# A change to a kernel

A Trainium2 kernel in raw Bass. Each change is traced through the code before it is run; then its result is given, and at the end why.

## The inputs

From the reference program:

~~~python
kernel_name = 'mk_adj_preln_d4_adj_r2_d3ab20'
~~~

The reference program's inputs, by name, type and shape:

~~~text
x: float32 [16, 512, 128]
adj: float32 [16, 512, 512]
nodemask: float32 [16, 512]
L0_gnn_W: float32 [128, 4, 32]
L0_gnn_a_src: float32 [4, 32]
L0_gnn_a_dst: float32 [4, 32]
L0_gnn_bias: float32 [128]
L1_gnn_W: float32 [7, 144, 128]
L1_gnn_W_edges: float32 [7, 16]
L1_gnn_b: float32 [512, 128]
L2_gnn_W: float32 [128, 128]
L2_gnn_b: float32 [128]
L3_gnn_gamma: float32 [128]
L3_gnn_beta: float32 [128]
L3_gnn_W_self: float32 [128, 128]
L3_gnn_W_neigh: float32 [128, 128]
~~~

## The kernel

This version passes the check below. Parts that the changes do not touch are left out, as marked.

~~~python
from contextlib import ExitStack
import concourse.bass as bass
from concourse import mybir
fp32 = mybir.dt.float32
bf16 = mybir.dt.bfloat16
ALU = mybir.AluOpType
ACT = mybir.ActivationFunctionType
AX = mybir.AxisListType
GRAPHS, N, F = 16, 512, 128
P = 128
T = N // P
HEADS = 4
# ... lines 13 to 17 left out
PARTS = 3
LN_EPS, DEG_EPS = 1e-5, 1e-8
SLOPE, SHIFT, EDGE = 0.2, 64.0, 0.5
ACT_SET = "natural_log_exp_and_others"
class Graph:
    def __init__(self, off, it=None):
        self.off, self.it, self.par = off, it, off % 2
# ... lines 25 to 29 left out
    def all(self, per):
        return self.th(per, per)
# ... lines 32 to 34 left out
    def has(self, n):
        return self.it is not None or self.off >= n
    def before(self, n):
        return Graph(self.off - n, self.it)
def of_graph(piece):
    return lambda g: None if g is None else piece(g)
def graph_kernel(nc, x, adj, nodemask, w0, a_src, a_dst, bias0, w1, w_edges, b1, w2, b2,
                 gamma, beta, w_self, w_neigh, out):
    ctx = ExitStack()
    with ctx:
        def sb(name, shape, dt=fp32):
            return ctx.enter_context(nc.sbuf_tensor(name, shape, dt))
        def sem(name):
            return ctx.enter_context(nc.semaphore(name))
        ident = sb("ident", [P, P])
# ... lines 50 to 52 left out
        w0c = sb("w0c", [P, F + 2 * HEADS])
        a_bc = sb("a_bc", [P, 2, F])
        wa_tmp = sb("wa_tmp", [P, 2, F])
        bias0_bc = sb("bias0_bc", [P, F])
        b2_bc = sb("b2_bc", [P, F])
        gamma_bc = sb("gamma_bc", [P, F])
        beta_bc = sb("beta_bc", [P, F])
        b1_sb = sb("b1_sb", [P, T, F])
        w1_sb = sb("w1_sb", [P, RELS, F])
        w1_edge = sb("w1_edge", [REL, RELS, F])
        edge_t = sb("edge_t", [REL, RELS])
        c_row = sb("c_row", [1, RELS, F])
        c_left = sb("c_left", [1, RELS * F])
        c_parts = sb("c_parts", [1, PARTS, RELS * F], bf16)
        c_rows = sb("c_rows", [P, RELS * F], bf16)
        ident_b = sb("ident_b", [P, P], bf16)
# ... lines 69 to 76 stand in the diff
        adj_tr = [sb(f"adj_tr{i}", [P, T, N]) for i in range(2)]
        x_in = [sb(f"x_in{i}", [P, T, F]) for i in range(2)]
        x1 = [sb(f"x1_{i}", [P, T, F]) for i in range(2)]
        y_out = sb("y_out", [P, T, F])
        sums = [sb(f"sums{i}", [P, 2, T]) for i in range(2)]
        deg = [sb(f"deg{i}", [P, 3, T]) for i in range(2)]
        zero_deg = [sb(f"zero_deg{i}", [P, 2, T]) for i in range(2)]
        deg_pow = [sb(f"deg_pow{i}", [P, 3, T]) for i in range(2)]
        scales = [sb(f"scales{i}", [P, 4, T]) for i in range(2)]
        sum_left = sb("sum_left", [P, 2, T])
        sum_cols = [sb(f"sum_cols{i}", [P, T, P], bf16) for i in range(2)]
        junk = sb("junk", [P, T, N], bf16)
        xb = [sb(f"xb{i}", [P, T, F]) for i in range(2)]
        st0 = sb("st0", [P, T, 6])
        mv0 = sb("mv0", [P, T, 2])
        ve0 = sb("ve0", [P, T])
# ... lines 93 to 95 left out
        h0t = sb("h0t", [P, N])
        mask = sb("mask", [P, T, N], bf16)
        nmask = sb("nmask", [P, T, N], bf16)
# ... lines 99 to 109 left out
        parts = [sb(f"part{i}", [P, T, HEADS, VAL], bf16) for i in range(PARTS)]
        pos = [sb(f"pos{i}", [P, T, N], bf16) for i in range(2)]
# ... lines 112 to 116 left out
        att = sb("att", [P, T, F])
        xe = sb("xe", [P, T, F])
        xf = sb("xf", [P, T, F])
        stl = sb("stl", [P, T, 6])
        mvl = sb("mvl", [P, T, 2])
        vel = sb("vel", [P, T])
        rstdl = sb("rstdl", [P, T])
        gl = sb("gl", [P, T, F])
        h1 = sb("h1", [P, T, F])
        h1t = sb("h1t", [P, N])
        aht = sb("aht", [P, N])
        atht = sb("atht", [P, N])
        sum_rows = sb("sum_rows", [P, N], bf16)
        x1b = sb("x1b", [P, T, F])
        best = sb("best", [P, T, F])
# ... lines 132 to 140 stand in the diff
        ve4 = sb("ve4", [P, T])
# ... lines 142 to 150 stand in the diff
        lg = sb("lg", [P, T, F])
        sp = sb("sp", [P, T, F])
        early_t = [ctx.enter_context(nc.psum_tensor(f"early_t{i}", [P, N], fp32)) for i in range(2)]
        early_a = ctx.enter_context(nc.psum_tensor("early_a", [P, 2, 512], fp32))
        late_a = [ctx.enter_context(nc.psum_tensor(f"late_a{i}", [P, 2, 512], fp32)) for i in range(2)]
        bank = [late_a[0][:, 0, :], late_a[0][:, 1, :], late_a[1][:, 0, :], late_a[1][:, 1, :]]
        gate_dve = sem("gate_dve")
        s_const = sem("s_const")
        s_adj = [sem(f"s_adj{i}") for i in range(2)]
        s_x = [sem(f"s_x{i}") for i in range(2)]
        s_store = sem("s_store")
        s_pool = sem("s_pool")
# ... lines 163 to 168 stand in the diff
        edges = sem("edges")
        nedges = sem("nedges")
        deg_in = sem("deg_in")
        deg_out = sem("deg_out")
        deg_ok = sem("deg_ok")
        cols_ok = sem("cols_ok")
        xb_ok = sem("xb_ok")
        bn0 = sem("bn0")
        pow0 = sem("pow0")
        cen0 = sem("cen0")
        h0_ok = sem("h0_ok")
        h0t_ps = sem("h0t_ps")
        h0t_sb = sem("h0t_sb")
        proj_ps = sem("proj_ps")
        hv_ok = sem("hv_ok")
# ... lines 184 to 200 left out
        num_ok = sem("num_ok")
        mean_ps = sem("mean_ps")
        end0 = sem("end0")
        bnl = sem("bnl")
        powl = sem("powl")
        cenl = sem("cenl")
        hl = sem("hl")
        sums_ps = sem("sums_ps")
        sums_sb = sem("sums_sb")
        h1t_ps = sem("h1t_ps")
        h1t_sb = sem("h1t_sb")
        hw_ps = sem("hw_ps")
        best_ok = sem("best_ok")
        x1b_ok = sem("x1b_ok")
        x2_ok = sem("x2_ok")
# ... lines 216 to 237 stand in the diff
        y_ok = sem("y_ok")
        CONST_LOADS = 13 + RELS
        block = ctx.enter_context(nc.Block())
        def run_steps(eng, step):
            step(None, None, Graph(0))
            step(None, Graph(0), Graph(1))
            with eng.Fori(0, (GRAPHS - 2) // 2) as it:
                for u in range(2):
                    step(Graph(u, it), Graph(1 + u, it), Graph(2 + u, it))
            step(Graph(GRAPHS - 2), Graph(GRAPHS - 1), None)
            step(Graph(GRAPHS - 1), None, None)
        @block.sync
        def _(sync):
            def load(g):
                if g.has(2):
                    sync.wait_ge(h1t_ps, g.before(2).th(3, 3))
                sync.dma_start(adj_in[g.par][:, :, :], adj[bass.ts(g.number(), 1), :, :].rearrange(
                    "g (t p) m -> p (g t) m", p=P)).then_inc(s_adj[g.par], 16)
# ... lines 256 to 259 left out
                sync.dma_start(x_in[g.par][:, :, :], x[bass.ts(g.number(), 1), :, :].rearrange(
                    "g (t p) f -> p (g t) f", p=P)).then_inc(s_x[g.par], 16)
            def store(g):
                sync.wait_ge(y_ok, g.all(1))
# ... lines 264 to 275 left out
        def _(pool):
            nc.gpsimd.memset(ident[:], 0.0).then_inc(s_pool, 1)
            pool.wait_ge(s_pool, 1)
            nc.gpsimd.affine_select(out=ident[:], in_=ident[:], compare_op=ALU.not_equal, fill=1.0,
                                    base=0, pattern=[[-1, P]], channel_multiplier=1).then_inc(s_pool, 1)
            nc.gpsimd.memset(half_neg[:], -0.5).then_inc(s_pool, 1)
            pool.wait_ge(s_pool, 3)
            @of_graph
            def add_bias(g):
                pool.wait_ge(s_x[g.par], g.loaded())
                if g.has(2):
                    pool.wait_ge(end0, g.before(2).all(7))
                nc.gpsimd.tensor_tensor(xb[g.par][:], x_in[g.par][:], bias0_bc[:].unsqueeze(1).broadcast_to([P, T, F]),
                                        ALU.add).then_inc(xb_ok, 1)
# ... lines 290 to 294 left out
            def degrees(g):
                pool.wait_ge(deg_in, g.all(3))
                nc.gpsimd.tensor_tensor(deg_pow[g.par][:].rearrange("p a t -> p (a t)"),
                                        deg[g.par][:].rearrange("p a t -> p (a t)"),
                                        half_neg[:], ALU.pow).then_inc(deg_out, 1)
            @of_graph
            def values(g):
# ... lines 302 to 305 left out
                for k in range(2):
                    last = nc.gpsimd.tensor_tensor(
                        val[:, :, :, k * GRP:k * GRP + HF],
                        hv[:].rearrange("p t (h f) -> p t h f", h=HEADS),
                        val[:, :, :, k * GRP + HF:k * GRP + GRP].broadcast_to([P, T, HEADS, HF]), ALU.mult)
# ... lines 311 to 318 left out
            def add_b1(g):
# ... lines 320 to 322 left out
                nc.gpsimd.tensor_tensor(x1b[:], x1[g.par][:], b1_sb[:], ALU.add).then_inc(x1b_ok, 1)
# ... lines 324 to 330 left out
                degrees(n)
                rstd(3)(g)
                rstd(1)(n)
            run_steps(nc.gpsimd, step)
        @block.scalar
        def _(act):
            nc.scalar.preload_act_table_set(ACT_SET)
            small = [
                (w0c[:, 0:F], w0.rearrange("d h f -> d (h f)")),
                (a_bc[:, 0, :], a_src.rearrange("h f -> (h f)").partition_broadcast(P)),
                (a_bc[:, 1, :], a_dst.rearrange("h f -> (h f)").partition_broadcast(P)),
                (bias0_bc[:], bias0.partition_broadcast(P)),
                (b2_bc[:], b2.partition_broadcast(P)),
                (gamma_bc[:], gamma.partition_broadcast(P)),
                (beta_bc[:], beta.partition_broadcast(P)),
# ... lines 346 to 352 stand in the diff
            for dst, src in small:
                act.dma_start(dst, src).then_inc(s_const, 16)
            for n, r in enumerate(ORDER):
                act.dma_start(w1_sb[:, n, :], w1[r, 0:F, :]).then_inc(s_const, 16)
            act.dma_start(edge_t[:], w_edges.rearrange("r d -> d r"), allow_slow_non_contiguous=True).then_inc(s_rows, 16)
            act.wait_ge(s_setup, 8)
            for row in range(2 * PARTS + 1):
                lo, hi = ((2, 4), (0, 2), (4, 7))[row // PARTS]
                act.dma_start(c_rows[row * PARTS:(row + 1) * PARTS, lo * F:hi * F],
                              c_parts[0:1, :, lo * F:hi * F]).then_inc(s_rows, 16)
            def scaled(dst, src, scale, func=ACT.Copy):
                for t in range(T):
                    last = nc.scalar.activation(dst[:, t, :], src[:, t, :], func, scale=scale[:, t:t + 1])
                return last
            @of_graph
            def adjacency(g):
                for t in range(T):
                    act.wait_ge(adj_ps, g.th(t + 1, T))
                    if t == 0:
                        if g.has(2):
                            act.wait_ge(g3_ps, g.before(2).all(1))
# ... lines 374 to 377 left out
                    nc.scalar.activation(adj_tr[g.par][:, t, :], early_t[t % 2][:], ACT.Copy,
                                         accum_out=sums[g.par][:, 0, t:t + 1]).then_inc(adj_sb, 1)
            @of_graph
            def row_sums(g):
                act.wait_ge(s_adj[g.par], g.loaded())
                if g.has(1):
                    act.wait_ge(row_sum, g.before(1).all(1))
                for t in range(T):
                    last = nc.scalar.activation(junk[:, t, :], adj_in[g.par][:, t, :], ACT.Copy,
                                                accum_out=sums[g.par][:, 1, t:t + 1])
                last.then_inc(row_sum, 1)
            @of_graph
            def hidden0(g):
# ... lines 391 to 394 left out
                scaled(h0, g0, rstd0).then_inc(h0_ok, 1)
            @of_graph
            def h0_transposed(g):
# ... lines 398 to 400 left out
                nc.scalar.copy(h0t[:], early_t[0][:]).then_inc(h0t_sb, 1)
            @of_graph
            def projected(g):
# ... lines 404 to 408 left out
                nc.scalar.copy(hv[:].rearrange("p (a b) f -> p a b f", a=2),
# ... lines 410 to 418 left out
            def weights(g):
# ... lines 420 to 423 left out
                nc.scalar.activation(val[:, :, :, GRP + HF], s_rel[:], ACT.Exp, bias=shift_c[:, 0:1],
                                     scale=SLOPE).then_inc(b_ok, 1)
# ... lines 426 to 430 left out
            def part_hi(g):
# ... lines 432 to 434 left out
                nc.scalar.copy(parts[0][:], val[:]).then_inc(hi_ok, 1)
            @of_graph
            def part_mid(g):
                act.wait_ge(rest_ok, g.all(1))
                nc.scalar.copy(parts[1][:], rest[:]).then_inc(mid_ok, 1)
            @of_graph
            def sums_across(g):
# ... lines 442 to 444 left out
                nc.scalar.copy(sum_rows[:], bank[3].bitcast(bf16)[:, 0:N]).then_inc(sums_sb, 1)
            @of_graph
            def hidden1(g):
# ... lines 448 to 451 left out
                scaled(h1, gl, rstdl).then_inc(hl, 1)
            def operand(k, dst):
                @of_graph
                def piece(g):
                    act.wait_ge(h1t_ps, g.th(k + 1, 3))
                    nc.scalar.copy(dst[:], bank[k]).then_inc(h1t_sb, 1)
                return piece
            @of_graph
            def hidden2(g):
                act.wait_ge(powl, g.th(2, 3))
                act.wait_ge(cenl, g.th(2, 3))
                if g.has(1):
                    act.wait_ge(h2t_ps, g.before(1).all(1))
                scaled(h2, gl, rstdl).then_inc(hl, 1)
            @of_graph
            def h2_transposed(g):
                act.wait_ge(h2t_ps, g.all(1))
# ... lines 469 to 506 stand in the diff
                nc.scalar.activation(mag[:], pre[:], ACT.Abs).then_inc(soft, 1)
                act.wait_ge(soft, g.th(1, 3))
                nc.scalar.activation(ex[:], mag[:], ACT.Exp, scale=-1.0).then_inc(soft, 1)
                act.wait_ge(soft, g.th(2, 3))
                nc.scalar.activation(lg[:], ex[:], ACT.Ln, bias=1.0).then_inc(soft, 1)
            act.wait_ge(s_setup, 4)
            def step(p, g, n):
                adjacency(n)
                sums_across(g)
                operand(0, h1t)(g)
                hidden0(n)
                h0_transposed(n)
                operand(1, aht)(g)
                projected(n)
                weights(n)
                operand(2, atht)(g)
                no_edges(n)
                part_hi(n)
                part_mid(n)
                softplus(p)
                row_sums(n)
# ... lines 528 to 540 stand in the diff
            V = nc.vector
            V.memset(c_rows[:], 0.0)
            V.memset(shift_c[:], SHIFT)
            V.memset(mean_w[:], 1.0 / N)
            for i in range(2):
                V.memset(sum_cols[i][:, :, 7 * PARTS:P], 0.0)
                last = V.memset(sum_cols[i][:, :, 6 * PARTS:7 * PARTS], 1.0)
            last.then_inc(s_setup, 1)
# ... lines 549 to 555 stand in the diff
            dve.wait_ge(s_setup_pe, 1)
            V.tensor_copy(w2_t[:], early_t[0][:, 0:P])
            V.tensor_copy(mask_t[:].rearrange("p g t -> p (g t)"), early_t[0][:, P:P + GRAPHS * T])
            V.tensor_copy(c_row[:].rearrange("p r f -> p (r f)"),
                          early_a[0:1, :, :].rearrange("p a n -> p (a n)")[:, 0:RELS * F]).then_inc(s_setup, 1)
            dve.wait_ge(s_setup, 3)
            c_flat = c_row[:].rearrange("p r f -> p (r f)")
            V.tensor_copy(c_parts[:, 0, :], c_flat).then_inc(s_setup, 1)
            dve.wait_ge(s_setup, 4)
            V.tensor_tensor(c_left[:], c_flat, c_parts[:, 0, :], ALU.subtract).then_inc(s_setup, 1)
            dve.wait_ge(s_setup, 5)
            V.tensor_copy(c_parts[:, 1, :], c_left[:]).then_inc(s_setup, 1)
            dve.wait_ge(s_setup, 6)
            V.tensor_tensor(c_parts[:, 2, :], c_left[:], c_parts[:, 1, :], ALU.subtract).then_inc(s_setup, 1)
            V.tensor_copy(ident_b[:], ident[:]).then_inc(s_setup, 1)
            def norm(src, g, stats, mv, ve, cen, relu, bn, per, k, cen_sig):
# ... lines 572 to 580 left out
                V.tensor_scalar(ve[:], mv[:, :, 1], LN_EPS, None, ALU.add).then_inc(bn, 1)
                for t in range(T):
                    if relu:
                        last = V.tensor_scalar(cen[:, t, :], src[:, t, :], mv[:, t, 0:1], 0.0,
                                               ALU.subtract, ALU.max)
                    else:
                        last = V.tensor_scalar(cen[:, t, :], src[:, t, :], mv[:, t, 0:1], None,
                                               ALU.subtract)
                last.then_inc(cen_sig, 1)
            @of_graph
            def norm0(g):
                dve.wait_ge(s_x[g.par], g.loaded())
                if g.has(1):
                    dve.wait_ge(h0_ok, g.before(1).all(1))
                norm(x_in[g.par], g, st0, mv0, ve0, g0, True, bn0, 3, 0, cen0)
            @of_graph
            def edge_mask(g):
                dve.wait_ge(adj_sb, g.all(T))
                if g.has(1):
                    dve.wait_ge(nedges, g.before(1).all(1))
                if g.has(1):
                    dve.wait_ge(pos_ok, g.before(1).all(HEADS))
                V.tensor_scalar(mask[:], adj_tr[g.par][:], EDGE, None, ALU.is_gt).then_inc(edges, 1)
            @of_graph
# ... lines 605 to 611 stand in the diff
                V.tensor_scalar(deg[g.par][:, 0, :], sums[g.par][:, 1, :], 1.0, DEG_EPS, ALU.add, ALU.add
                                ).then_inc(deg_in, 1)
                dve.wait_ge(deg_in, g.th(2, 3))
                V.tensor_tensor(deg[g.par][:, 1:3, :], sums[g.par][:], zero_deg[g.par][:], ALU.add
                                ).then_inc(deg_in, 1)
                cols = sum_cols[g.par][:, :, 0:6 * PARTS].rearrange("p t (a i j) -> p a t i j", a=2, i=PARTS)
                thrice = [P, 2, T, PARTS]
                if g.has(2):
                    dve.wait_ge(sums_ps, g.before(2).all(1))
                V.tensor_copy(cols[:, :, :, 0, :], sums[g.par][:].unsqueeze(3).broadcast_to(thrice)).then_inc(cols_ok, 1)
                dve.wait_ge(cols_ok, g.th(1, 4))
                V.tensor_tensor(sum_left[:], sums[g.par][:], cols[:, :, :, 0, 0], ALU.subtract).then_inc(cols_ok, 1)
                dve.wait_ge(cols_ok, g.th(2, 4))
                V.tensor_copy(cols[:, :, :, 1, :], sum_left[:].unsqueeze(3).broadcast_to(thrice)).then_inc(cols_ok, 1)
                dve.wait_ge(cols_ok, g.th(3, 4))
                V.tensor_tensor(cols[:, :, :, 2, :], sum_left[:].unsqueeze(3).broadcast_to(thrice), cols[:, :, :, 1, :],
                                ALU.subtract).then_inc(cols_ok, 1)
            @of_graph
            def scores(g):
# ... lines 631 to 643 left out
                V.tensor_scalar(neg_s[:], sd[:, :, 0, :], -1.0, None, ALU.mult).then_inc(negs_ok, 1)
            @of_graph
            def node_scales(g):
                dve.wait_ge(deg_out, g.all(1))
                sc, dp, zd = scales[g.par], deg_pow[g.par], zero_deg[g.par]
                V.tensor_tensor(sc[:, 0, :], zd[:, 0, :], dp[:, 1, :], ALU.subtract)
                V.tensor_tensor(sc[:, 1, :], dp[:, 2, :], zd[:, 1, :], ALU.subtract)
                V.tensor_tensor(sc[:, 2, :], dp[:, 0, :],
                                mask_t[:, bass.ts(g.number(), 1), :].rearrange("p g t -> p (g t)"), ALU.mult
# ... lines 653 to 658 left out
            def weights(g):
                dve.wait_ge(smax_ps, g.all(1))
                top = early_a[:, 1, 0:HEADS].unsqueeze(1).broadcast_to([P, T, HEADS])
                V.tensor_tensor(s_rel[:], sd[:, :, 0, :], top, ALU.subtract)
                V.tensor_tensor(d_top[:], sd[:, :, 1, :], top, ALU.add).then_inc(rel_ok, 1)
                dve.wait_ge(rel_ok, g.th(1, 2))
                V.tensor_scalar(d_low[:], d_top[:], SLOPE - 1.0, 0.0, ALU.mult, ALU.min).then_inc(rel_ok, 1)
            @of_graph
            def part_rest(g):
# ... lines 668 to 670 left out
                V.tensor_tensor(rest[:], val[:], parts[0][:], ALU.subtract).then_inc(rest_ok, 1)
            @of_graph
            def part_lo(g):
# ... lines 674 to 676 left out
                V.tensor_tensor(parts[2][:], rest[:], parts[1][:], ALU.subtract).then_inc(lo_ok, 1)
            def head(h):
                @of_graph
                def piece(g):
# ... lines 681 to 687 left out
                    for t in range(T):
                        last = V.scalar_tensor_tensor(pos[h % 2][:, t, :], early_t[(h + 1) % 2][:],
                                                      neg_s[:, t, h:h + 1], mask[:, t, :],
                                                      ALU.is_gt, ALU.mult)
                    last.then_inc(pos_ok, 1)
                return piece
            def pair(g, q):
# ... lines 695 to 703 left out
                for a in range(2):
                    last = V.tensor_tensor(low[:, 2 * a:2 * a + 2, :, :], acc[a][:, :, :, GRP:VAL],
                                           a2[:, 2 * a:2 * a + 2, hs].unsqueeze(3).broadcast_to([P, 2, 2, GRP]),
                                           ALU.mult)
                last.then_inc(low_ok, 1)
                dve.wait_ge(low_ok, g.th(q + 1, 2))
                for a in range(2):
                    last = V.tensor_tensor(num[:, 2 * a:2 * a + 2, hs, :], acc[a][:, :, :, 0:GRP],
                                           low[:, 2 * a:2 * a + 2, :, :], ALU.subtract)
                last.then_inc(num_ok, 1)
            @of_graph
            def attention(g):
# ... lines 716 to 719 left out
                V.tensor_tensor(den[:], num[:, :, :, HF], empty[:], ALU.add).then_inc(end0, 1)
                dve.wait_ge(mean_ps, g.all(1))
                V.tensor_tensor(xe[:].rearrange("p t (h f) -> p t h f", h=HEADS),
                                early_t[1][:, 0:F].rearrange("p (h f) -> p h f", h=HEADS).unsqueeze(1).broadcast_to(
                                    [P, T, HEADS, HF]),
                                empty[:].unsqueeze(3).broadcast_to([P, T, HEADS, HF]), ALU.mult).then_inc(end0, 1)
# ... lines 726 to 729 left out
                V.tensor_tensor(xf[:], xe[:], xb[g.par][:], ALU.add).then_inc(end0, 1)
                dve.wait_ge(end0, g.th(4, 7))
                V.tensor_tensor(att[:].rearrange("p t (h f) -> p t h f", h=HEADS), num[:, :, :, 0:HF],
                                rden[:].unsqueeze(3).broadcast_to([P, T, HEADS, HF]), ALU.mult).then_inc(end0, 1)
# ... lines 734 to 736 left out
                V.tensor_tensor(x1[g.par][:], att[:], xf[:], ALU.add).then_inc(end0, 1)
            @of_graph
            def norm1(g):
# ... lines 740 to 742 left out
                norm(x1[g.par], g, stl, mvl, vel, gl, True, bnl, 12, 0, cenl)
            def largest(t):
                @of_graph
                def piece(g):
                    dve.wait_ge(hw_ps, g.th(t + 1, T))
                    V.tensor_reduce(best[:, t, :], late_a[t % 2][:].rearrange("p a n -> p (a n)")[:, 0:RELS * F]
                                    .rearrange("p (r f) -> p f r", f=F), AX.X, ALU.max).then_inc(best_ok, 1)
                return piece
            @of_graph
            def residual1(g):
                dve.wait_ge(best_ok, g.all(T))
                dve.wait_ge(x1b_ok, g.all(1))
                V.tensor_tensor(x2[:], best[:], x1b[:], ALU.add).then_inc(x2_ok, 1)
            @of_graph
            def norm2(g):
                dve.wait_ge(x2_ok, g.all(1))
# ... lines 759 to 771 stand in the diff
            @of_graph
            def norm3(g):
                dve.wait_ge(x3_ok, g.all(1))
                dve.wait_ge(hl, g.th(2, 2))
                norm(x3, g, stl, mvl, vel, gl, True, bnl, 12, 2, cenl)
            @of_graph
            def norm4(g):
                dve.wait_ge(cenl, g.th(3, 3))
                for t in range(T):
                    last = V.bn_stats(stl[:, t, :], gl[:, t, :])
                last.then_inc(bnl, 1)
                dve.wait_ge(bnl, g.th(10, 12))
                dve.sem_inc(gate_dve, 1)
                for t in range(T):
                    last = V.bn_aggr(mv4[:, t, :], stl[:, t, :])
                last.then_inc(bnl, 1)
                dve.wait_ge(bnl, g.th(11, 12))
                V.scalar_tensor_tensor(ve4[:], vel[:], LN_EPS, mv4[:, :, 1], ALU.mult, ALU.add).then_inc(bnl, 1)
                for t in range(T):
                    last = V.scalar_tensor_tensor(xg[:, t, :], gl[:, t, :], mv4[:, t, 0:1], gamma_bc[:],
                                                  ALU.subtract, ALU.mult)
                last.then_inc(xg_ok, 1)
            @of_graph
            def affine(g):
# ... lines 796 to 802 stand in the diff
                                                  ALU.mult, ALU.add)
# ... lines 804 to 816 stand in the diff
                dve.wait_ge(pre_ok, g.all(1))
                V.scalar_tensor_tensor(sp[:], pre[:], 0.0, lg[:], ALU.max, ALU.add).then_inc(sp_ok, 1)
                dve.wait_ge(sp_ok, g.all(1))
                V.tensor_tensor(y_out[:], sp[:], x3[:], ALU.add).then_inc(y_ok, 1)
            def step(p, g, n):
                norm0(n)
                edge_mask(n)
                scores(n)
                head(0)(n)
                top_score(n)
                weights(n)
                head(1)(n)
                largest(0)(g)
                part_rest(n)
                largest(1)(g)
                part_lo(n)
                largest(2)(g)
                largest(3)(g)
                residual1(g)
                norm2(g)
# ... lines 837 to 843 stand in the diff
                residual2(g)
                norm3(g)
                norm4(g)
                affine(g)
                node_scales(n)
                attention(n)
                norm1(n)
                laplace(g)
            run_steps(nc.vector, step)
        @block.tensor
        def _(pe):
            mm, tr = nc.tensor.matmul, nc.tensor.transpose
            pe.wait_ge(s_pool, 2)
            pe.wait_ge(s_const, 16 * CONST_LOADS)
            pe.wait_ge(s_rows, 16)
            tr(early_t[0][:, 0:P], w2_in[:], ident[:])
            tr(early_t[0][:, P:P + GRAPHS * T], mask_in[:], ident[0:GRAPHS * T, 0:GRAPHS * T])
            for n, r in enumerate(ORDER):
                last = mm(early_a[0:1, n // 4, (n % 4) * F:(n % 4 + 1) * F], edge_t[:, r:r + 1], w1_edge[:, r, :],
# ... lines 863 to 866 left out
            def adjacency(g):
                pe.wait_ge(s_adj[g.par], g.loaded())
                for t in range(T):
# ... lines 870 to 877 left out
                    for i in range(T):
                        last = tr(early_t[t % 2][:, i * P:(i + 1) * P], adj_in[g.par][:, i, t * P:(t + 1) * P],
                                  ident[:])
                    last.then_inc(adj_ps, 1)
            @of_graph
            def h0_transposed(g):
                pe.wait_ge(adj_sb, g.th(3, T))
                pe.wait_ge(h0_ok, g.all(1))
                for t in range(T):
                    last = tr(early_t[0][:, t * P:(t + 1) * P], h0[:, t, :], ident[:])
                last.then_inc(h0t_ps, 1)
            @of_graph
            def project(g):
# ... lines 891 to 893 left out
                for t in range(T):
                    last = mm(early_a[:, t // 2, (t % 2) * 136:(t % 2 + 1) * 136], h0t[:, t * P:(t + 1) * P], w0c[:],
                              start=True, stop=True)
                last.then_inc(proj_ps, 1)
            def head(h):
                @of_graph
                def piece(g):
# ... lines 901 to 903 left out
                    if hh == 0:
# ... lines 905 to 910 left out
                        for i in range(T):
                            for t in range(T):
                                for n in range(PARTS):
                                    o = (i % 2) * 2 * VAL
                                    mm(early_a[:, i // 2, o:o + 2 * VAL].rearrange("p (h v) -> p h v", h=2)[:, :, GRP:VAL],
                                       nmask[:, t, i * P:(i + 1) * P], parts[n][:, t, 2 * q:2 * q + 2, GRP:VAL],
                                       start=(i % 2 == 0 and t == 0 and n == 0), stop=False, skip_group_check=True)
                    pe.wait_ge(pos_ok, g.th(h + 1, HEADS))
                    for i in range(T):
                        o = ((i % 2) * 2 + hh) * VAL
                        for t in range(T):
                            for n in range(PARTS):
                                last = mm(early_a[:, i // 2, o:o + VAL], pos[h % 2][:, t, i * P:(i + 1) * P],
                                          parts[n][:, t, h, :], start=False,
                                          stop=(i % 2 == 1 and hh == 1 and t == T - 1 and n == PARTS - 1),
                                          skip_group_check=True)
# ... lines 927 to 934 left out
            def top_rows(g):
                pe.wait_ge(smaxp_ok, g.all(1))
                pe.wait_ge(hv_ok, g.all(1))
                tr(early_a[0:HEADS, 0, 0:P], smax_p[:], ident[:]).then_inc(smaxp_ps, 1)
            @of_graph
            def top_all(g):
                pe.wait_ge(smaxt_ok, g.all(1))
                mm(early_a[:, 1, 0:HEADS], smax_t[:, 0:1].broadcast_to([HEADS, P]), ident[0:HEADS, 0:HEADS],
                   start=True, stop=True).then_inc(smax_ps, 1)
            def spread(g, h):
                if h == 0:
                    pe.wait_ge(adj_sb, g.all(T))
                elif h == 1:
                    pe.wait_ge(h0t_sb, g.all(1))
                else:
                    pe.wait_ge(pos_ok, g.th(h - 1, HEADS))
                for i in range(T):
                    last = tr(early_t[(h + 1) % 2][:, i * P:(i + 1) * P],
                              sd[:, i, 1, h:h + 1].broadcast_to([P, P]), ident[:])
                last.then_inc(dbc_ps, 1)
            @of_graph
            def finish(g):
                pe.wait_ge(pos_ok, g.th(3, HEADS))
                for t in range(T):
                    last = mm(early_t[1][:, 0:F], mean_w[:], hv[:, t, :], start=(t == 0), stop=(t == T - 1))
                last.then_inc(mean_ps, 1)
            @of_graph
# ... lines 962 to 968 stand in the diff
                pe.wait_ge(hl, g.th(1, 2))
                if g.has(1):
                    pe.wait_ge(xnt_sb, g.before(1).all(1))
                for t in range(T):
                    last = tr(bank[0][:, t * P:(t + 1) * P], h1[:, t, :], ident[:])
                last.then_inc(h1t_ps, 1)
                if g.has(1):
                    pe.wait_ge(pre_ok, g.before(1).all(1))
                pe.wait_ge(adj_sb, g.all(T))
                for t in range(T):
                    last = mm(bank[1], h1[:, t, :], adj_tr[g.par][:, t, :], start=(t == 0), stop=(t == T - 1))
                last.then_inc(h1t_ps, 1)
            @of_graph
            def norm1_tr(g):
                for t in range(T):
                    last = mm(bank[2], h1[:, t, :], adj_in[g.par][:, t, :], start=(t == 0), stop=(t == T - 1))
                last.then_inc(h1t_ps, 1)
            @of_graph
            def relations(g):
                pe.wait_ge(s_rows, 16 * 8)
                for t in range(T):
                    if t == 0:
                        pe.wait_ge(h1t_sb, g.th(3, 3))
                        pe.wait_ge(sums_sb, g.all(1))
                    elif t >= 2:
                        pe.wait_ge(best_ok, g.th(t - 1, T))
                    blk = slice(t * P, (t + 1) * P)
                    acc = late_a[t % 2]
                    mm(acc[:, 0, 0:2 * F], aht[:, blk], w1_sb[:, 0:2, :], start=True, stop=False, skip_group_check=True)
                    mm(acc[:, 0, 2 * F:4 * F], atht[:, blk], w1_sb[:, 2:4, :], start=False, stop=False, skip_group_check=True)
                    mm(acc[:, 0, :], sum_rows[:, blk], c_rows[:, 0:4 * F], start=False, stop=True, skip_group_check=True)
                    mm(acc[:, 1, 0:3 * F], h1t[:, blk], w1_sb[:, 4:7, :], start=True, stop=False)
                    mm(acc[:, 1, 0:3 * F], sum_rows[:, blk], c_rows[:, 4 * F:7 * F], start=False, stop=True
                       ).then_inc(hw_ps, 1)
            @of_graph
            def conv(g):
                pe.wait_ge(hl, g.th(2, 2))
                pe.wait_ge(best_ok, g.all(T))
# ... lines 1007 to 1053 stand in the diff
                h0_transposed(n)
                project(n)
                spread01(n)
                top_rows(n)
                norm1_tr(g)
                top_all(n)
                relations(g)
                head(0)(n)
# ... lines 1062 to 1068 stand in the diff
                norm3(g)
                laplace(g)
            run_steps(nc.tensor, step)
_INS = ["x", "adj", "nodemask", "L0_gnn_W", "L0_gnn_a_src", "L0_gnn_a_dst", "L0_gnn_bias", "L1_gnn_W",
        "L1_gnn_W_edges", "L1_gnn_b", "L2_gnn_W", "L2_gnn_b", "L3_gnn_gamma", "L3_gnn_beta",
        "L3_gnn_W_self", "L3_gnn_W_neigh"]
_OUT = ((GRAPHS, N, F), "float32")
def kernel(**inputs):
    import numpy as np
    import concourse.bacc as bacc
    from concourse.bass_utils import run_bass_kernel_spmd as run
    nc = bacc.Bacc("TRN2", target_bir_lowering=False, num_devices=1)
    arrays, args = {}, []
    for name in _INS:
        a = np.ascontiguousarray(inputs[name])
        arrays[f"in_{name}"] = a
# ... lines 1085 to 1089 left out
~~~

## The check

Each version is built for the chip and then run in the instruction-level simulator with its race detector on. The run must end, and the outputs must be finite and agree with the reference within bounds. A version can fail by a data race, a semaphore race, a deadlock, NaN or inf, wrong values, a read of memory that it has not written, or a refusal by the build. The simulator fills memory that was never written with NaN and refuses most reads of bytes that still belong to an earlier tile. The race detector takes semaphore waits and drains, with what follows from them, as order. Queue order serves between TensorE's matmuls and transposes, except in the row-tile case below; on another engine it does not order a compute instruction's write after an earlier compute instruction's read, whatever the distance. It also counts as data races, when nothing orders them, two engines on one PSUM bank and 32-partition quadrant, reads included; two matmuls from different row tiles of one tiling mode into one bank and quadrant; and two Pool instructions in which different Q7 cores both read or both write the same 16 partitions, the cores being counted from each operand's start partition. A wait on an engine's compute instruction covers its earlier compute instructions. Most reads of SBUF or PSUM bytes last written under another tensor's name are refused, padding included.

## Change 1, to the kernel above

~~~diff
--- before.py
+++ after.py
@@ -69,8 +69,11 @@
         w2_in = sb("w2_in", [P, F])
         w2_t = sb("w2_t", [P, F])
         w3_self = sb("w3_self", [P, F])
-        w3_neigh = sb("w3_neigh", [P, F])
-        w3_sum = sb("w3_sum", [P, F])
+        w3_both = sb("w3_both", [P, 2, F])
+        b2_left = sb("b2_left", [P, F])
+        b2_parts = sb("b2_parts", [P, PARTS, F], bf16)
+        b2_rows = sb("b2_rows", [P, F], bf16)
+        ones_b = sb("ones_b", [P, P], bf16)
         mask_in = sb("mask_in", [GRAPHS * T, P])
         mask_t = sb("mask_t", [P, GRAPHS, T])
         adj_in = [sb(f"adj_in{i}", [P, T, N]) for i in range(2)]
@@ -132,9 +135,7 @@
         x2 = sb("x2", [P, T, F])
         h2 = sb("h2", [P, T, F])
         h2t = sb("h2t", [P, N])
-        lin2 = sb("lin2", [P, T, F])
         y2 = sb("y2", [P, T, F])
-        ay2t = sb("ay2t", [P, N])
         r2 = sb("r2", [P, T, F])
         x3 = sb("x3", [P, T, F])
         mv4 = sb("mv4", [P, T, 2])
@@ -142,9 +143,7 @@
         xg = sb("xg", [P, T, F])
         xn = sb("xn", [P, T, F])
         xnt = sb("xnt", [P, N])
-        z3 = sb("z3", [P, T, F])
-        g3t = sb("g3t", [P, N])
-        p2 = sb("p2", [P, T, F])
+        u3 = sb("u3", [P, T, F])
         pre = sb("pre", [P, T, F])
         mag = sb("mag", [P, T, F])
         ex = sb("ex", [P, T, F])
@@ -163,6 +162,7 @@
         s_setup = sem("s_setup")
         s_setup_pe = sem("s_setup_pe")
         s_rows = sem("s_rows")
+        s_b2 = sem("s_b2")
         adj_ps = sem("adj_ps")
         adj_sb = sem("adj_sb")
         row_sum = sem("row_sum")
@@ -216,22 +216,17 @@
         h2t_ps = sem("h2t_ps")
         h2t_sb = sem("h2t_sb")
         lin2_ps = sem("lin2_ps")
-        lin2_ok = sem("lin2_ok")
         y2_ok = sem("y2_ok")
         ay2_ps = sem("ay2_ps")
-        ay2_sb = sem("ay2_sb")
-        back_ps = sem("back_ps")
         r2_ok = sem("r2_ok")
         x3_ok = sem("x3_ok")
         xg_ok = sem("xg_ok")
         xn_ok = sem("xn_ok")
         xnt_ps = sem("xnt_ps")
         xnt_sb = sem("xnt_sb")
-        z3_ok = sem("z3_ok")
+        lap_ps = sem("lap_ps")
+        u3_ok = sem("u3_ok")
         g3_ps = sem("g3_ps")
-        g3_sb = sem("g3_sb")
-        p3_ps = sem("p3_ps")
-        p2_ok = sem("p2_ok")
         pre_ok = sem("pre_ok")
         soft = sem("soft")
         sp_ok = sem("sp_ok")
@@ -346,7 +341,7 @@
                 (b1_sb[:], b1.rearrange("(t p) f -> p t f", p=P)),
                 (w2_in[:], w2),
                 (w3_self[:], w_self),
-                (w3_neigh[:], w_neigh),
+                (w3_both[:, 1, :], w_neigh),
                 (mask_in[:], nodemask.rearrange("g (t p) -> (g t) p", p=P)),
                 (w1_edge[:], w1[:, F:F + REL, :].rearrange("r d o -> d r o")),
             ]
@@ -469,38 +464,26 @@
                 nc.scalar.copy(h2t[:], bank[0]).then_inc(h2t_sb, 1)
             @of_graph
             def conv_in(g):
-                act.wait_ge(lin2_ok, g.all(1))
-                scaled(y2, lin2, deg_pow[g.par][:, 0, :]).then_inc(y2_ok, 1)
-            @of_graph
-            def conv_out(g):
+                act.wait_ge(lin2_ps, g.all(1))
+                scaled(y2, bank[1].rearrange("p (t f) -> p t f", t=T), deg_pow[g.par][:, 0, :]).then_inc(y2_ok, 1)
+            @of_graph
+            def conv_relu(g):
                 act.wait_ge(ay2_ps, g.all(1))
-                nc.scalar.copy(ay2t[:], bank[2]).then_inc(ay2_sb, 1)
-            @of_graph
-            def conv_relu(g):
-                act.wait_ge(back_ps, g.all(1))
                 if g.has(1):
                     act.wait_ge(x3_ok, g.before(1).all(1))
-                scaled(r2, bank[3].rearrange("p (t f) -> p t f", t=T), scales[g.par][:, 2, :],
+                scaled(r2, bank[2].rearrange("p (t f) -> p t f", t=T), scales[g.par][:, 2, :],
                        ACT.Relu).then_inc(r2_ok, 1)
-            @of_graph
-            def laplace_in(g):
-                act.wait_ge(xn_ok, g.all(1))
-                scaled(z3, xn, scales[g.par][:, 1, :]).then_inc(z3_ok, 1)
             @of_graph
             def xn_transposed(g):
                 act.wait_ge(xnt_ps, g.all(1))
                 nc.scalar.copy(xnt[:], bank[0]).then_inc(xnt_sb, 1)
             @of_graph
-            def laplace_out(g):
-                act.wait_ge(g3_ps, g.all(1))
-                nc.scalar.copy(g3t[:], bank[1]).then_inc(g3_sb, 1)
-            @of_graph
-            def laplace_scaled(g):
-                act.wait_ge(p3_ps, g.all(1))
-                if g.has(1):
-                    act.wait_ge(pre_ok, g.before(1).all(1))
-                scaled(p2, bank[3].rearrange("p (t f) -> p t f", t=T), scales[g.par][:, 0, :]
-                       ).then_inc(p2_ok, 1)
+            def laplace_in(g):
+                act.wait_ge(lap_ps, g.all(1))
+                for t in range(T):
+                    last = nc.scalar.activation(u3[:, t, :], late_a[1][:, t // 2, (t % 2) * 2 * F + F:(t % 2 + 1) * 2 * F],
+                                                ACT.Copy, scale=scales[g.par][:, 1, t:t + 1])
+                last.then_inc(u3_ok, 1)
             @of_graph
             def softplus(g):
                 act.wait_ge(pre_ok, g.all(1))
@@ -528,13 +511,10 @@
                 hidden2(g)
                 h2_transposed(g)
                 conv_in(g)
-                conv_out(g)
                 conv_relu(g)
+                xn_transposed(g)
                 laplace_in(g)
-                xn_transposed(g)
-                laplace_out(g)
                 hidden1(n)
-                laplace_scaled(g)
             run_steps(nc.scalar, step)
         @block.vector
         def _(dve):
@@ -549,7 +529,20 @@
             dve.wait_ge(s_const, 16 * CONST_LOADS)
             V.tensor_tensor(wa_tmp[:], a_bc[:], w0c[:, 0:F].unsqueeze(1).broadcast_to([P, 2, F]), ALU.mult
                             ).then_inc(s_setup, 1)
-            V.tensor_tensor(w3_sum[:], w3_self[:], w3_neigh[:], ALU.add)
+            V.tensor_tensor(w3_both[:, 0, :], w3_self[:], w3_both[:, 1, :], ALU.add)
+            V.memset(ones_b[:], 1.0)
+            V.tensor_copy(b2_parts[:, 0, :], b2_bc[:]).then_inc(s_b2, 1)
+            dve.wait_ge(s_b2, 1)
+            V.tensor_tensor(b2_left[:], b2_bc[:], b2_parts[:, 0, :], ALU.subtract).then_inc(s_b2, 1)
+            V.tensor_scalar(b2_rows[:], b2_parts[:, 0, :], ident[:, 0:1], None, ALU.mult).then_inc(s_b2, 1)
+            dve.wait_ge(s_b2, 2)
+            V.tensor_copy(b2_parts[:, 1, :], b2_left[:]).then_inc(s_b2, 1)
+            dve.wait_ge(s_b2, 4)
+            V.tensor_tensor(b2_parts[:, 2, :], b2_left[:], b2_parts[:, 1, :], ALU.subtract).then_inc(s_b2, 1)
+            V.scalar_tensor_tensor(b2_rows[:], b2_parts[:, 1, :], ident[:, 1:2], b2_rows[:], ALU.mult, ALU.add
+                                   ).then_inc(s_b2, 1)
+            dve.wait_ge(s_b2, 6)
+            V.scalar_tensor_tensor(b2_rows[:], b2_parts[:, 2, :], ident[:, 2:3], b2_rows[:], ALU.mult, ALU.add)
             dve.wait_ge(s_setup, 2)
             V.tensor_reduce(w0c[:, F:F + 2 * HEADS], wa_tmp[:].rearrange("p a (h f) -> p (a h) f", h=HEADS),
                             AX.X, ALU.add)
@@ -605,7 +598,7 @@
             def degrees(g):
                 dve.wait_ge(row_sum, g.all(1))
                 if g.has(2):
-                    dve.wait_ge(p3_ps, g.before(2).all(1))
+                    dve.wait_ge(g3_ps, g.before(2).all(1))
                 if g.has(2):
                     dve.wait_ge(deg_ok, g.before(2).all(1))
                 V.tensor_scalar(zero_deg[g.par][:], sums[g.par][:], 0.0, None, ALU.is_equal).then_inc(deg_in, 1)
@@ -759,13 +752,6 @@
                 dve.wait_ge(hl, g.th(1, 2))
                 norm(x2, g, stl, mvl, vel, gl, True, bnl, 12, 1, cenl)
             @of_graph
-            def conv(g):
-                dve.wait_ge(lin2_ps, g.all(1))
-                if g.has(1):
-                    dve.wait_ge(y2_ok, g.before(1).all(1))
-                V.tensor_tensor(lin2[:], bank[1].rearrange("p (t f) -> p t f", t=T),
-                                b2_bc[:].unsqueeze(1).broadcast_to([P, T, F]), ALU.add).then_inc(lin2_ok, 1)
-            @of_graph
             def residual2(g):
                 dve.wait_ge(r2_ok, g.all(1))
                 V.tensor_tensor(x3[:], x2[:], r2[:], ALU.add).then_inc(x3_ok, 1)
@@ -796,7 +782,6 @@
                 dve.wait_ge(powl, g.all(3))
                 dve.wait_ge(xg_ok, g.all(1))
                 if g.has(1):
-                    dve.wait_ge(z3_ok, g.before(1).all(1))
                     dve.wait_ge(xnt_ps, g.before(1).all(1))
                 for t in range(T):
                     last = V.scalar_tensor_tensor(xn[:, t, :], xg[:, t, :], rstdl[:, t:t + 1], beta_bc[:],
@@ -804,13 +789,16 @@
                 last.then_inc(xn_ok, 1)
             @of_graph
             def laplace(g):
-                dve.wait_ge(p2_ok, g.all(1))
+                dve.wait_ge(g3_ps, g.all(1))
                 if g.has(1):
                     dve.wait_ge(s_store, g.before(1).all(16))
                 if g.has(1):
                     dve.wait_ge(soft, g.before(1).all(3))
-                V.tensor_tensor(pre[:], p2[:], bank[2].rearrange("p (t f) -> p t f", t=T), ALU.add
-                                ).then_inc(pre_ok, 1)
+                for t in range(T):
+                    last = V.scalar_tensor_tensor(pre[:, t, :], bank[1][:, t * F:(t + 1) * F], scales[g.par][:, 0, t:t + 1],
+                                                  late_a[1][:, t // 2, (t % 2) * 2 * F:(t % 2) * 2 * F + F],
+                                                  ALU.mult, ALU.add)
+                last.then_inc(pre_ok, 1)
             @of_graph
             def softplus(g):
                 dve.wait_ge(soft, g.all(3))
@@ -837,7 +825,6 @@
                 softplus(p)
                 degrees(n)
                 head(2)(n)
-                conv(g)
                 if n:
                     pair(n, 0)
                 head(3)(n)
@@ -962,7 +949,7 @@
             def norm1(g):
                 pe.wait_ge(cols_ok, g.all(4))
                 if g.has(1):
-                    pe.wait_ge(p2_ok, g.before(1).all(1))
+                    pe.wait_ge(pre_ok, g.before(1).all(1))
                 for t in range(T):
                     last = tr(bank[3].bitcast(bf16)[:, t * P:(t + 1) * P], sum_cols[g.par][:, t, :], ident_b[:])
                 last.then_inc(sums_ps, 1)
@@ -1007,47 +994,42 @@
                 for t in range(T):
                     last = tr(bank[0][:, t * P:(t + 1) * P], h2[:, t, :], ident[:])
                 last.then_inc(h2t_ps, 1)
+                mm(bank[1], ones_b[:], b2_rows[:].unsqueeze(1).broadcast_to([P, T, F]), start=True, stop=False,
+                   skip_group_check=True)
                 pe.wait_ge(h2t_sb, g.all(1))
                 for t in range(T):
-                    last = mm(bank[1][:, t * F:(t + 1) * F], h2t[:, t * P:(t + 1) * P], w2_t[:], start=True, stop=True)
+                    last = mm(bank[1][:, t * F:(t + 1) * F], h2t[:, t * P:(t + 1) * P], w2_t[:], start=False,
+                              stop=(t == T - 1), skip_group_check=True)
                 last.then_inc(lin2_ps, 1)
             @of_graph
             def conv_product(g):
                 pe.wait_ge(y2_ok, g.all(1))
-                for t in range(T):
-                    mm(bank[2], y2[:, t, :], adj_tr[g.par][:, t, :], start=(t == 0), stop=False, skip_group_check=True)
-                for t in range(T):
-                    last = mm(bank[2][:, t * P:(t + 1) * P], y2[:, t, :], ident[:], start=False, stop=(t == T - 1),
-                              skip_group_check=True)
+                for i in range(T):
+                    own = bank[2][:, i * F:(i + 1) * F]
+                    for t in range(T):
+                        mm(own, adj_tr[g.par][:, t, i * P:(i + 1) * P], y2[:, t, :], start=(t == 0), stop=False)
+                    last = mm(own, ident[:], y2[:, i, :], start=False, stop=True)
                 last.then_inc(ay2_ps, 1)
-            @of_graph
-            def back(g):
-                pe.wait_ge(ay2_sb, g.all(1))
-                for t in range(T):
-                    last = tr(bank[3][:, t * P:(t + 1) * P], ay2t[:, t * P:(t + 1) * P], ident[:])
-                last.then_inc(back_ps, 1)
             @of_graph
             def norm3(g):
                 pe.wait_ge(xn_ok, g.all(1))
                 for t in range(T):
                     last = tr(bank[0][:, t * P:(t + 1) * P], xn[:, t, :], ident[:])
                 last.then_inc(xnt_ps, 1)
-                pe.wait_ge(z3_ok, g.all(1))
-                pe.wait_ge(lin2_ok, g.all(1))
-                for t in range(T):
-                    last = mm(bank[1], z3[:, t, :], adj_tr[g.par][:, t, :], start=(t == 0), stop=(t == T - 1))
-                last.then_inc(g3_ps, 1)
             @of_graph
             def laplace(g):
                 pe.wait_ge(xnt_sb, g.all(1))
-                pe.wait_ge(ay2_sb, g.all(1))
-                for t in range(T):
-                    mm(bank[2][:, t * F:(t + 1) * F], xnt[:, t * P:(t + 1) * P], w3_sum[:], start=True, stop=True)
-                pe.wait_ge(g3_sb, g.all(1))
                 pe.wait_ge(r2_ok, g.all(1))
                 for t in range(T):
-                    last = mm(bank[3][:, t * F:(t + 1) * F], g3t[:, t * P:(t + 1) * P], w3_neigh[:], start=True, stop=True)
-                last.then_inc(p3_ps, 1)
+                    last = mm(late_a[1][:, t // 2, (t % 2) * 2 * F:(t % 2 + 1) * 2 * F], xnt[:, t * P:(t + 1) * P],
+                              w3_both[:], start=True, stop=True)
+                last.then_inc(lap_ps, 1)
+                pe.wait_ge(u3_ok, g.all(1))
+                for i in range(T):
+                    for t in range(T):
+                        last = mm(bank[1][:, i * F:(i + 1) * F], adj_tr[g.par][:, t, i * P:(i + 1) * P], u3[:, t, :],
+                                  start=(t == 0), stop=(t == T - 1))
+                last.then_inc(g3_ps, 1)
             def step(p, g, n):
                 adjacency(n)
                 norm1(g)
@@ -1062,7 +1044,6 @@
                 head(1)(n)
                 conv(g)
                 conv_product(g)
-                back(g)
                 head(2)(n)
                 head(3)(n)
                 finish(n)
~~~

### Trace

1. The hunks in order.
- Buffers: `w3_neigh` and `w3_sum` become `w3_both` [P,2,F]. `b2_left`, `b2_parts`, `b2_rows` and `ones_b` are new. `lin2`, `ay2t`, `z3`, `g3t` and `p2` go, and `u3` comes.
- Semaphores: `s_b2`, `lap_ps` and `u3_ok` are new. `lin2_ok`, `ay2_sb`, `back_ps`, `z3_ok`, `g3_sb`, `p3_ps` and `p2_ok` go.
- ACT load list: `w_neigh` lands in `w3_both[:, 1, :]`; the number of loads is unchanged.
- ACT pieces: `conv_in` reads `bank[1]`, `conv_relu` reads `bank[2]`, and `laplace_in` reads `late_a[1]` into `u3`.
- ACT step: order `xn_transposed`, `laplace_in`, `hidden1(n)`.
- DVE setup: `w3_both[:, 0, :]`, `ones_b`, and a three-way bf16 split of b2 placed in rows of `b2_rows` through `ident` columns 0 to 2.
- DVE pieces: `degrees` waits `g3_ps`, `conv` is removed, `affine` loses `z3_ok`, and `laplace` joins `bank[1]` with `late_a[1]`.
- PE: the bias enters through a matmul into `bank[1]`, `conv_product` and `laplace` use the adjacency as stationary operand, and `back` is removed.

2. Load count. `small` holds seven visible entries, then b1, w2_in, w3_self, w3_both, mask_in and w1_edge: 13. With seven `w1` loads that is 20 = `13 + RELS`, so `s_const` reaches 320 and covers `b2_bc`, `w3_self` and `w3_both[:, 1, :]`.

3. The `s_b2` counts. The first copy gives 1. After `wait_ge(s_b2, 1)`, `b2_left` gives 2 and the first `b2_rows` gives 3. After the wait for 2, the mid copy gives 4; the wait for 4 covers both `b2_parts[:, 1, :]` and the first `b2_rows`. The low part gives 5 and the second `b2_rows` 6; the wait for 6 covers both. Every increment comes from DVE in its own order, so read-after-write inside the split is closed by waits.

4. Who orders the `ident` read? The new line is `V.tensor_scalar(b2_rows[:], b2_parts[:, 0, :], ident[:, 0:1], None, ALU.mult)`. The writers of `ident` are Pool's `memset(ident[:], 0.0).then_inc(s_pool, 1)` and `affine_select(...).then_inc(s_pool, 1)`. A DVE reader needs `s_pool >= 2`, or something that follows from it.
The DVE program from its start is fully printed: memsets, `last.then_inc(s_setup, 1)`, `dve.wait_ge(s_const, 320)`, `wa_tmp`, `w3_both`, `ones_b`, then the split. There is no `s_pool` wait. `s_const` is raised only by DMAs that ACT issues after `preload_act_table_set`, and ACT waits on nothing of Pool's before them. `s_b2` is DVE's own.

5. Could a later wait cover it? The passing code also reads `ident` on DVE, in `V.tensor_copy(ident_b[:], ident[:])`, but that follows `dve.wait_ge(s_setup_pe, 1)`. PE runs `pe.wait_ge(s_pool, 2)` before its setup transposes, so that read inherits Pool's order. The new reads stand before `dve.wait_ge(s_setup, 2)`, hence before the `s_setup_pe` wait. The reads of columns 0, 1 and 2 of `ident` are therefore unordered against Pool's `memset` and `affine_select`. The loads may well finish later in time, but time is not order to the detector. This is a data race on every schedule.

6. Operand legality of the new `laplace` on DVE: `scalar_tensor_tensor(pre[:, t, :], bank[1][...], scales..., late_a[1][...])`. `bank[1]` is `late_a[0][:, 1, :]`, in PSUM, and `late_a[1]` is also PSUM. The Trainium skill's PSUM page says a VectorE instruction may take at most one tensor input from PSUM, and that with two the second reads as zeros without an error. The former code copied one side to SBUF as `p2` first. This is a second fault: a builder check may refuse it, and otherwise on the chip the `xn @ w3_sum` term would be lost. The page describes no refusal, and the printed code shows no such check.

7. Bias matmul. `mm(bank[1], ones_b, b2_rows broadcast, start=True)` clears and writes the whole 2 KiB bank: 4 × 128 fp32 columns. The four h2t matmuls with `start=False` then add. `b2_rows` is zero beyond partition 2, so 128 ones sum three parts back to b2. Is `b2_rows` ready for PE? Its last write precedes DVE's last six `s_setup` increments, ACT waits `s_setup >= 8` before the `c_rows` DMAs, and `relations` waits `s_rows` at `16 * 8` before `conv`. Closed.

8. `conv_product`. For block i, `own` is 128 columns of `bank[2]`, and each group finishes before the next `start=True`, so clearing the bits harms nothing. The result [m, f] is the sum over n of adj_tr[n, m]·y2[n, f], plus the identity term: the old product untransposed. `bank[2]`'s old reader is covered by `best_ok` in `conv`.

9. `laplace` on PE, middle graph. t = 0..3 writes halves of banks 2, 2, 3, 3, each 256 columns. `r2_ok` ends ACT's read of `bank[2]`; `best_ok` earlier ended the read of bank 3. ACT takes columns F to 2F, the w_neigh half, after `lap_ps`. Then `u3_ok` releases the adjacency product into `bank[1]`, whose ACT reader finished at `y2_ok`. DVE reads only after `g3_ps`, so no two engines meet in a bank here. Algebraically, scaling rows after the w_neigh product equals scaling before it.

10. Reuse and removed waits. `y2(g)` follows `lin2_ps(g)`, which PE reaches after its earlier reads of `y2`. `u3(g)` follows `lap_ps(g)` in the same way. `norm1` on PE now waits `pre_ok` of the graph before, which covers banks 2 and 3. ACT's `adjacency` waits `g3_ps`, now the last read of `adj_tr`. The cross-engine chain xn, xnt, lap, u3, g3, pre runs forward in each step order, so no cycle appears.

11. Weighing. The `ident` race is shown by printed lines and holds on every schedule, at setup, so it is met first in the run. The two-PSUM-input instruction would come earlier only if the build refuses it, which is not established; without refusal it would give wrong values after the race. The forecast is a data race, with a refusal by the build as the main alternative.

Verdict before the run: it fails with a data race (chance of passing: 3 in 100).

### Result

The version was refused by the build.

~~~text
AssertionError: scalar_tensor_tensor: in0 and in1 cannot both be in PSUM; an instruction reads at most one non-scalar input from PSUM (copy one to SBUF first)
  line 238, in run_steps: step(None, Graph(0), Graph(1))
  line 838, in step: laplace(g)
  line 40, in <lambda>: return lambda g: None if g is None else piece(g)
  line 798, in laplace: last = V.scalar_tensor_tensor(pre[:, t, :], bank[1][:, t * F:(t + 1) * F], scales[g.par][:, 0, t:t + 1],
~~~

## Trying a fix

Step 6 found this: `bank[1]` and `late_a[1]` are the message's `in0` and `in1`, and line 798 is that instruction, met first in the call at line 238. One side must reach SBUF, by ACT, which already reads `late_a[1]`. Steps 4 and 5's `ident` race also needs its wait.

~~~diff
--- before.py
+++ after.py
@@ -145,4 +145,5 @@
         xnt = sb("xnt", [P, N])
         u3 = sb("u3", [P, T, F])
+        own3 = sb("own3", [P, T, F])
         pre = sb("pre", [P, T, F])
         mag = sb("mag", [P, T, F])
@@ -482,4 +483,5 @@
                 act.wait_ge(lap_ps, g.all(1))
                 for t in range(T):
+                    nc.scalar.copy(own3[:, t, :], late_a[1][:, t // 2, (t % 2) * 2 * F:(t % 2) * 2 * F + F])
                     last = nc.scalar.activation(u3[:, t, :], late_a[1][:, t // 2, (t % 2) * 2 * F + F:(t % 2 + 1) * 2 * F],
                                                 ACT.Copy, scale=scales[g.par][:, 1, t:t + 1])
@@ -532,4 +534,5 @@
             V.tensor_tensor(w3_both[:, 0, :], w3_self[:], w3_both[:, 1, :], ALU.add)
             V.memset(ones_b[:], 1.0)
+            dve.wait_ge(s_pool, 2)
             V.tensor_copy(b2_parts[:, 0, :], b2_bc[:]).then_inc(s_b2, 1)
             dve.wait_ge(s_b2, 1)
@@ -797,5 +800,5 @@
                 for t in range(T):
                     last = V.scalar_tensor_tensor(pre[:, t, :], bank[1][:, t * F:(t + 1) * F], scales[g.par][:, 0, t:t + 1],
-                                                  late_a[1][:, t // 2, (t % 2) * 2 * F:(t % 2) * 2 * F + F],
+                                                  own3[:, t, :],
                                                   ALU.mult, ALU.add)
                 last.then_inc(pre_ok, 1)
~~~

DVE's join keeps one PSUM input. ACT's copies precede its last `u3` write, so `u3_ok` and then `g3_ps` cover them. The next graph's copies follow `lap_ps`, which PE reaches after `pre_ok` of the graph before. `s_pool` at 2 orders `ident`, as on PE. `own3` takes 2048 bytes per partition, less than the removed buffers freed. The rest of the rewritten convolution has not yet run, and some waits are left out, so a hidden fault remains possible. Chance of passing: 84 in 100.

The patched version failed with a data race.

~~~text
RaceCondition: Single-core race (core 0)
WRITE(x3) without proper synchronization with prior op READ(x3) which is DVE instruction #2101, but this WRITE is only synchronized with DVE instructions through #2100.
Prior Instruction I-1789 : DVE TensorTensor wait:S[sp_ok]>=15 out=[dt.float32@y_out_set:[[512, 128], [1, 512]]] in=[dt.float32@sp_set:[[512, 128], [1, 512]], dt.float32@x3_set:[[512, 128], [1, 512]]] op=AluOpType.add  update:S[y_ok]++1
Current Instruction I-1791 : DVE TensorTensor wait:S[r2_ok]>=16 out=[dt.float32@x3_set:[[512, 128], [1, 512]]] in=[dt.float32@x2_set:[[512, 128], [1, 512]], dt.float32@r2_set:[[512, 128], [1, 512]]] op=AluOpType.add  update:S[x3_ok]++1
~~~

### A second try, on top of the first

The refusal is gone, and a fault that it hid shows. DVE's `softplus` of graph 14 reads `x3` in the add with `y_ok` (the wait `sp_ok>=15`). Then `residual2` of graph 15, after `r2_ok>=16`, writes `x3`. In that step `n` is None, so `degrees`, `head` and `pair` put nothing between them. The removed `conv` gave `lin2_ok` after `softplus(p)`, and ACT's `conv_in` waited for it, so `r2_ok` also covered the read. The change to `act.wait_ge(lin2_ps, g.all(1))` ended that path: the chain to `r2_ok` no longer leaves DVE after the read, hence #2101 against #2100. A repair has to order the read before the write. `residual2` is the place, since it alone writes `x3`, and `y_ok` already marks the read.

~~~diff
--- before.py
+++ after.py
@@ -758,4 +758,6 @@
             def residual2(g):
                 dve.wait_ge(r2_ok, g.all(1))
+                if g.has(1):
+                    dve.wait_ge(y_ok, g.before(1).all(1))
                 V.tensor_tensor(x3[:], x2[:], r2[:], ALU.add).then_inc(x3_ok, 1)
             @of_graph
~~~

`y_ok` rises once per graph, and DVE issues `softplus(p)` before `residual2(g)`, so the wait for the graph before is always met and cannot deadlock. It completes the `x3` read before the write. `pre` is covered through `xn_ok` to `g3_ps`, and the next write of `sp` by the new wait. The simulator had already reached the last graph, which leaves chiefly the closing steps and the compared values as risk. Chance of passing: 88 in 100.

The patched version passed the check.

The run confirms that the `x3` race is gone and that one PSUM operand is accepted; the patched version was not run on a chip. The patch cures both reported faults. With `own3` copied ahead of each `u3` block, PE's adjacency product waits for the copies too, and one more SBUF buffer is kept. The `x3` race is one by the check's rule: its read and write stand on DVE in program order, and no run shows that a chip would meet it.

## Why change 1 failed

The rule, in the message and in the Trainium skill's PSUM page, allows a VectorE instruction one tensor input from PSUM. Before the change `laplace` met it because ACT's `laplace_scaled` had put one side in SBUF as `p2`.

The second fault falls under the check's rule that queue order on DVE does not order a write after an earlier read: a wait, a drain, or a chain that leaves DVE after the read, must do it.

On a chip. The build refuses this version, so no program exists and nothing reaches a chip.

The trace in hindsight. Step 6 found the exact instruction and both PSUM operands, then left it as "a builder check may refuse it". Step 11 ranked it below the race because refusal "is not established". It granted that a refusal would come earlier, since the version is built before it is simulated; its false step was to rank the refusal as the less likely outcome. The operand pair was already shown to be illegal; that the builder asserts on it is shown by the message alone.

The race of steps 4 and 5 was never run without its cure. The printed lines support it, and the patched version has `dve.wait_ge(s_pool, 2)` before the `ident` reads.

Step 10, on reuse and removed waits, passed over `x3`. Removing `lin2_ok` also removed the order between the read of `x3` in `softplus(p)` and its write in `residual2(g)`. The run of the first try shows that this fails in the last step with two graphs, and the patched version closes it with a wait on `y_ok`.

To carry over. When a change feeds a VectorE instruction straight from PSUM instead of from an SBUF copy, trace each tensor input back to its allocation and count the PSUM ones; two are refused while the kernel is built, before any race can be seen. When it also removes a piece with its semaphore, look for every earlier read or write that the removed increment covered, in the first and last steps too.
